# Moving the fp16 high/low split of the next pair's q and k from ScalarE and VectorE to GpSimd, with new ready semaphores

A Trainium2 kernel in raw Bass, reviewed for correctness before it was run.

## The reference

~~~python
import numpy as np
import jax
import jax.numpy as jnp
def _softmax(x, axis=-1):
    return jax.nn.softmax(x, axis=axis)
def _gelu(x):
    return jax.nn.gelu(x, approximate=True)
def _silu(x):
    return jax.nn.silu(x)
def _sigmoid(x):
    return jax.nn.sigmoid(x)
def _layernorm(x, axis=-1, eps=1e-05):
    m = jnp.mean(x, axis=axis, keepdims=True)
    v = jnp.var(x, axis=axis, keepdims=True)
    return (x - m) / jnp.sqrt(v + eps)
def _scatter_add(tgt, idx, src, axis=0):
    return tgt.at[idx].add(src)
def _segment_sum(src, seg, n):
    return jax.ops.segment_sum(src, seg, n)
kernel_name = 'mk_audio_tower_d1_tok_aud1d768_r4_af593a'
def setup_inputs(seed: int=0):
    np.random.seed(seed)
    _w = jnp.asarray
    def _rec_inputs():
        import jax
        import jax.numpy as jnp
        _rk = jax.random.key(seed)
        x = 8.9527e-05 + 1.00009 * jax.random.normal(jax.random.fold_in(_rk, 1), (4, 120000), jnp.float32)
        return x
    x = _rec_inputs()
    def _L0_tok_setup():
        import jax, jax.numpy as jnp
        import numpy as np
        from jax import lax
        CONV_LAYERS = [(128, 10, 5), (128, 3, 2), (128, 3, 2), (128, 3, 2), (128, 3, 2), (128, 2, 2)]
        NUM_GROUPS = 32
        EPS = 1e-05
        EMBED_DIM = 192
        def _block(x, cw, cb, gw, gb, stride):
            y = lax.conv_general_dilated(x, cw, (stride,), 'VALID', dimension_numbers=('NCH', 'OIH', 'NCH'))
            y = y + cb[None, :, None]
            B, C, T = y.shape
            yg = y.reshape(B, NUM_GROUPS, C // NUM_GROUPS * T)
            mu = yg.mean(axis=-1, keepdims=True)
            var = yg.var(axis=-1, keepdims=True)
            yn = ((yg - mu) * lax.rsqrt(var + EPS)).reshape(B, C, T)
            yn = yn * gw[None, :, None] + gb[None, :, None]
            return jax.nn.gelu(yn)
        def _forward(x, conv_params, pw, pb):
            h = x[:, None, :]
            for (cw, cb, gw, gb), (_, _, s) in zip(conv_params, CONV_LAYERS):
                h = _block(h, cw, cb, gw, gb, s)
            h = jnp.transpose(h, (0, 2, 1))
            return jnp.einsum('bfc,ec->bfe', h, pw) + pb
        key = jax.random.key(seed)
        ks = jax.random.split(key, 16)
        inp = {'x': jax.random.normal(ks[0], (2, 80000), dtype=jnp.float32)}
        in_c = 1
        for li, (oc, k, s) in enumerate(CONV_LAYERS):
            lim = 1.0 / np.sqrt(in_c * k)
            inp[f'cw{li}'] = jax.random.uniform(jax.random.fold_in(ks[1], li), (oc, in_c, k), jnp.float32, -lim, lim)
            inp[f'cb{li}'] = jax.random.uniform(jax.random.fold_in(ks[2], li), (oc,), jnp.float32, -lim, lim)
            inp[f'gw{li}'] = jnp.ones((oc,), jnp.float32)
            inp[f'gb{li}'] = jnp.zeros((oc,), jnp.float32)
            in_c = oc
        lim = 1.0 / np.sqrt(128)
        inp['pw'] = jax.random.uniform(ks[3], (EMBED_DIM, 128), jnp.float32, -lim, lim)
        inp['pb'] = jax.random.uniform(ks[4], (EMBED_DIM,), jnp.float32, -lim, lim)
        return inp
    _L0_tok_all = _L0_tok_setup()
    _L0_tok_in = {k: v for k, v in _L0_tok_all.items() if k in ('cw0', 'cb0', 'gw0', 'gb0', 'cw1', 'cb1', 'gw1', 'gb1', 'cw2', 'cb2', 'gw2', 'gb2', 'cw3', 'cb3', 'gw3', 'gb3', 'cw4', 'cb4', 'gw4', 'gb4', 'cw5', 'cb5', 'gw5', 'gb5', 'pw', 'pb')}
    del _L0_tok_all
    def _L0_attn_setup():
        import jax, jax.numpy as jnp
        import numpy as np
        D_HEAD = 64
        IGNORE = -100000.0
        key = jax.random.key(seed)
        ks = jax.random.split(key, 5)
        B, S, D, H, M = (2, 512, 192, 12, D_HEAD)
        scale = 0.05
        return {'x': jax.random.normal(ks[0], (B, S, D), jnp.float32), 'W_Q': jax.random.normal(ks[1], (H, D, M), jnp.float32) * scale, 'b_Q': jnp.zeros((H, M), jnp.float32), 'W_K': jax.random.normal(ks[2], (H, D, M), jnp.float32) * scale, 'b_K': jnp.zeros((H, M), jnp.float32), 'W_V': jax.random.normal(ks[3], (H, D, M), jnp.float32) * scale, 'b_V': jnp.zeros((H, M), jnp.float32), 'W_O': jax.random.normal(ks[4], (H, M, D), jnp.float32) * scale, 'b_O': jnp.zeros((D,), jnp.float32)}
    _L0_attn_all = _L0_attn_setup()
    _L0_attn_in = {k: v for k, v in _L0_attn_all.items() if k in ('W_Q', 'b_Q', 'W_K', 'b_K', 'W_V', 'b_V', 'W_O', 'b_O')}
    del _L0_attn_all
    def _L0_ffn_setup():
        import jax, jax.numpy as jnp
        import numpy as np
        B, S, D, E = (8, 256, 192, 8)
        F = 4 * D
        key = jax.random.key(seed)
        ks = jax.random.split(key, 5)
        scale = 0.02
        x = jax.random.normal(ks[0], (B, S, D), jnp.float32)
        gate_w = jax.random.normal(ks[1], (D, E), jnp.float32) * scale
        gate_b = jnp.zeros((E,), jnp.float32)
        w1 = jax.random.normal(ks[2], (E, D, F), jnp.float32) * scale
        b1 = jnp.zeros((E, F), jnp.float32)
        w2 = jax.random.normal(ks[3], (E, F, D), jnp.float32) * scale
        b2 = jnp.zeros((E, D), jnp.float32)
        return {'x': x, 'gate_w': gate_w, 'gate_b': gate_b, 'w1': w1, 'b1': b1, 'w2': w2, 'b2': b2}
    _L0_ffn_all = _L0_ffn_setup()
    _L0_ffn_in = {k: v for k, v in _L0_ffn_all.items() if k in ('gate_w', 'gate_b', 'w1', 'b1', 'w2', 'b2')}
    del _L0_ffn_all
    return {'x': x, 'L0_tok_cw0': _L0_tok_in['cw0'], 'L0_tok_cb0': _L0_tok_in['cb0'], 'L0_tok_gw0': _L0_tok_in['gw0'], 'L0_tok_gb0': _L0_tok_in['gb0'], 'L0_tok_cw1': _L0_tok_in['cw1'], 'L0_tok_cb1': _L0_tok_in['cb1'], 'L0_tok_gw1': _L0_tok_in['gw1'], 'L0_tok_gb1': _L0_tok_in['gb1'], 'L0_tok_cw2': _L0_tok_in['cw2'], 'L0_tok_cb2': _L0_tok_in['cb2'], 'L0_tok_gw2': _L0_tok_in['gw2'], 'L0_tok_gb2': _L0_tok_in['gb2'], 'L0_tok_cw3': _L0_tok_in['cw3'], 'L0_tok_cb3': _L0_tok_in['cb3'], 'L0_tok_gw3': _L0_tok_in['gw3'], 'L0_tok_gb3': _L0_tok_in['gb3'], 'L0_tok_cw4': _L0_tok_in['cw4'], 'L0_tok_cb4': _L0_tok_in['cb4'], 'L0_tok_gw4': _L0_tok_in['gw4'], 'L0_tok_gb4': _L0_tok_in['gb4'], 'L0_tok_cw5': _L0_tok_in['cw5'], 'L0_tok_cb5': _L0_tok_in['cb5'], 'L0_tok_gw5': _L0_tok_in['gw5'], 'L0_tok_gb5': _L0_tok_in['gb5'], 'L0_tok_pw': _L0_tok_in['pw'], 'L0_tok_pb': _L0_tok_in['pb'], 'L0_attn_W_Q': _L0_attn_in['W_Q'], 'L0_attn_b_Q': _L0_attn_in['b_Q'], 'L0_attn_W_K': _L0_attn_in['W_K'], 'L0_attn_b_K': _L0_attn_in['b_K'], 'L0_attn_W_V': _L0_attn_in['W_V'], 'L0_attn_b_V': _L0_attn_in['b_V'], 'L0_attn_W_O': _L0_attn_in['W_O'], 'L0_attn_b_O': _L0_attn_in['b_O'], 'L0_ffn_gate_w': _L0_ffn_in['gate_w'], 'L0_ffn_gate_b': _L0_ffn_in['gate_b'], 'L0_ffn_w1': _L0_ffn_in['w1'], 'L0_ffn_b1': _L0_ffn_in['b1'], 'L0_ffn_w2': _L0_ffn_in['w2'], 'L0_ffn_b2': _L0_ffn_in['b2']}
def reference(x, L0_tok_cw0, L0_tok_cb0, L0_tok_gw0, L0_tok_gb0, L0_tok_cw1, L0_tok_cb1, L0_tok_gw1, L0_tok_gb1, L0_tok_cw2, L0_tok_cb2, L0_tok_gw2, L0_tok_gb2, L0_tok_cw3, L0_tok_cb3, L0_tok_gw3, L0_tok_gb3, L0_tok_cw4, L0_tok_cb4, L0_tok_gw4, L0_tok_gb4, L0_tok_cw5, L0_tok_cb5, L0_tok_gw5, L0_tok_gb5, L0_tok_pw, L0_tok_pb, L0_attn_W_Q, L0_attn_b_Q, L0_attn_W_K, L0_attn_b_K, L0_attn_W_V, L0_attn_b_V, L0_attn_W_O, L0_attn_b_O, L0_ffn_gate_w, L0_ffn_gate_b, L0_ffn_w1, L0_ffn_b1, L0_ffn_w2, L0_ffn_b2):
    import jax
    import jax.numpy as jnp
    def _L0_tok_ref(x, cw0, cb0, gw0, gb0, cw1, cb1, gw1, gb1, cw2, cb2, gw2, gb2, cw3, cb3, gw3, gb3, cw4, cb4, gw4, gb4, cw5, cb5, gw5, gb5, pw, pb):
        import jax, jax.numpy as jnp
        import numpy as np
        from jax import lax
        CONV_LAYERS = [(128, 10, 5), (128, 3, 2), (128, 3, 2), (128, 3, 2), (128, 3, 2), (128, 2, 2)]
        NUM_GROUPS = 32
        EPS = 1e-05
        EMBED_DIM = 192
        def _block(x, cw, cb, gw, gb, stride):
            y = lax.conv_general_dilated(x, cw, (stride,), 'VALID', dimension_numbers=('NCH', 'OIH', 'NCH'))
            y = y + cb[None, :, None]
            B, C, T = y.shape
            yg = y.reshape(B, NUM_GROUPS, C // NUM_GROUPS * T)
            mu = yg.mean(axis=-1, keepdims=True)
            var = yg.var(axis=-1, keepdims=True)
            yn = ((yg - mu) * lax.rsqrt(var + EPS)).reshape(B, C, T)
            yn = yn * gw[None, :, None] + gb[None, :, None]
            return jax.nn.gelu(yn)
        def _forward(x, conv_params, pw, pb):
            h = x[:, None, :]
            for (cw, cb, gw, gb), (_, _, s) in zip(conv_params, CONV_LAYERS):
                h = _block(h, cw, cb, gw, gb, s)
            h = jnp.transpose(h, (0, 2, 1))
            return jnp.einsum('bfc,ec->bfe', h, pw) + pb
        conv_params = [(cw0, cb0, gw0, gb0), (cw1, cb1, gw1, gb1), (cw2, cb2, gw2, gb2), (cw3, cb3, gw3, gb3), (cw4, cb4, gw4, gb4), (cw5, cb5, gw5, gb5)]
        return _forward(x, conv_params, pw, pb)
    def _L0_attn_ref(x, W_Q, b_Q, W_K, b_K, W_V, b_V, W_O, b_O):
        import jax, jax.numpy as jnp
        import numpy as np
        D_HEAD = 64
        IGNORE = -100000.0
        q = jnp.einsum('bqd,hdm->bqhm', x, W_Q) + b_Q
        k = jnp.einsum('bkd,hdm->bkhm', x, W_K) + b_K
        v = jnp.einsum('bkd,hdm->bkhm', x, W_V) + b_V
        scores = jnp.einsum('bqhm,bkhm->bhqk', q, k) / jnp.sqrt(jnp.asarray(D_HEAD, q.dtype))
        S = x.shape[1]
        causal = jnp.arange(S)[:, None] >= jnp.arange(S)[None, :]
        scores = jnp.where(causal[None, None, :, :], scores, jnp.asarray(IGNORE, scores.dtype))
        pattern = jax.nn.softmax(scores, axis=-1)
        z = jnp.einsum('bhqk,bkhm->bqhm', pattern, v)
        attn_out = jnp.einsum('bqhm,hmd->bqd', z, W_O) + b_O
        return attn_out
    def _L0_ffn_ref(x, gate_w, gate_b, w1, b1, w2, b2):
        import jax, jax.numpy as jnp
        import numpy as np
        B, S, D, E = (8, 256, 192, 8)
        F = 4 * D
        orig_shape = x.shape
        xt = x.reshape(-1, x.shape[-1])
        gates = jax.nn.softmax(xt @ gate_w + gate_b, axis=-1)
        expert_idx = jnp.argmax(gates, axis=-1)
        out = jnp.zeros_like(xt)
        n_experts = w1.shape[0]
        for e in range(n_experts):
            h = jax.nn.gelu(xt @ w1[e] + b1[e], approximate=False)
            y = h @ w2[e] + b2[e]
            out = jnp.where((expert_idx == e)[:, None], y, out)
        return out.reshape(orig_shape)
    h = _L0_tok_ref(x, L0_tok_cw0, L0_tok_cb0, L0_tok_gw0, L0_tok_gb0, L0_tok_cw1, L0_tok_cb1, L0_tok_gw1, L0_tok_gb1, L0_tok_cw2, L0_tok_cb2, L0_tok_gw2, L0_tok_gb2, L0_tok_cw3, L0_tok_cb3, L0_tok_gw3, L0_tok_gb3, L0_tok_cw4, L0_tok_cb4, L0_tok_gw4, L0_tok_gb4, L0_tok_cw5, L0_tok_cb5, L0_tok_gw5, L0_tok_gb5, L0_tok_pw, L0_tok_pb)
    h = h + _L0_attn_ref(_layernorm(h, axis=-1), L0_attn_W_Q, L0_attn_b_Q, L0_attn_W_K, L0_attn_b_K, L0_attn_W_V, L0_attn_b_V, L0_attn_W_O, L0_attn_b_O)
    h = h + _L0_ffn_ref(_layernorm(h, axis=-1), L0_ffn_gate_w, L0_ffn_gate_b, L0_ffn_w1, L0_ffn_b1, L0_ffn_w2, L0_ffn_b2)
    return h
_drawn_inputs = setup_inputs
def setup_inputs(seed=0):
    import zlib
    import numpy as np
    out = dict(_drawn_inputs(seed))
    spreads = {'L0_tok_gw0': (1.0, 0.2),
     'L0_tok_gb0': (0.0, 0.1),
     'L0_tok_gw1': (1.0, 0.2),
     'L0_tok_gb1': (0.0, 0.1),
     'L0_tok_gw2': (1.0, 0.2),
     'L0_tok_gb2': (0.0, 0.1),
     'L0_tok_gw3': (1.0, 0.2),
     'L0_tok_gb3': (0.0, 0.1),
     'L0_tok_gw4': (1.0, 0.2),
     'L0_tok_gb4': (0.0, 0.1),
     'L0_tok_gw5': (1.0, 0.2),
     'L0_tok_gb5': (0.0, 0.1),
     'L0_attn_b_Q': (0.0, 0.729),
     'L0_attn_b_K': (0.0, 0.8),
     'L0_attn_b_V': (0.0, 0.1),
     'L0_attn_b_O': (0.0, 0.1),
     'L0_ffn_gate_b': (0.0, 0.1),
     'L0_ffn_b1': (0.0, 0.1),
     'L0_ffn_b2': (0.0, 0.1)}
    factors = {}
    for name, (base, spread) in spreads.items():
        noise = np.random.default_rng([zlib.crc32(name.encode()), seed]).standard_normal(out[name].shape)
        drawn = base * np.exp(spread * noise) if base else spread * noise
        out[name] = jnp.asarray(drawn.astype(out[name].dtype))
    for name, factor in factors.items():
        out[name] = (out[name] * factor).astype(out[name].dtype)
    return out
~~~

## The kernel before

This version passed the check below.

Parts that the change does not touch are left out, as marked.

~~~python
from contextlib import ExitStack
import numpy as np
import concourse.bass as bass
from concourse import mybir
BATCH, SAMPLES = 4, 120000
COLS, PITCH = 125, 126
ROWS = [192, 96, 48, 24, 12, 6]
CONV_LAYERS, CH, GROUP = 6, 128, 4
TAPS0, STRIDE0 = 10, 5
PER_COL = SAMPLES // COLS
SUB, NBLK = 6, 32
WIN = STRIDE0 * (SUB - 1) + TAPS0
WSCALE = 64.0
BLK_STEP = SUB * STRIDE0
D, HEADS, DH, EXPERTS, FF = 192, 12, 64, 8, 768
D1 = D - 128
PAIRS = HEADS // 2
TOK = ROWS[5] * COLS
SEQ = TOK - 1
TT = -(-TOK // 128)
LASTM = TOK - 128 * (TT - 1)
TILES = BATCH * TT
SLOT_TILES = (BATCH * SEQ + EXPERTS * 127) // 128
EPS = 1e-5
SCALE = DH ** -0.5
MASKED = -8.0e5
ACT_ENGINE, DVE_ENGINE = "act", "dve"
def tile_rows(i):
    return LASTM if i == TT - 1 else 128
def tower_jobs():
# ... lines 31 to 34 left out
    for j in range(8):
        jobs += [("conv0", (j, i), (ACT_ENGINE,)) for i in range(3)]
        while t < ROWS[1] // 8 and min(16 * t + 16, ROWS[0] - 1) // 24 <= j - 1:
            jobs.append(("conv", (1, 8 * t, (4, 4)), (ACT_ENGINE,)))
            t += 1
    while t < ROWS[1] // 8:
        jobs.append(("conv", (1, 8 * t, (4, 4)), (ACT_ENGINE,)))
        t += 1
    jobs.append(("group", (1,), (DVE_ENGINE,)))
    for layer in range(2, CONV_LAYERS):
        r = 0
        while r < ROWS[layer]:
            cut = (3, 3) if layer == 5 else (4, 4) if ROWS[layer] - r >= 8 else (4,)
            jobs.append(("conv", (layer, r, cut), (ACT_ENGINE,)))
            r += sum(cut)
        jobs.append(("group", (layer,), (DVE_ENGINE,)))
    jobs += [("embed", (0,), (DVE_ENGINE,)), ("embed", (1,), (DVE_ENGINE,))]
    jobs += [("xtr", (0,), (DVE_ENGINE,)), ("xtr", (1,), (ACT_ENGINE,)), ("xtr", (2,), (DVE_ENGINE,))]
    jobs += [("q", (), (ACT_ENGINE, DVE_ENGINE)), ("k", (), (ACT_ENGINE, DVE_ENGINE)), ("v", (), (ACT_ENGINE,))]
    jobs += [("s", (k,), (ACT_ENGINE,)) for k in range(2)]
    return jobs
PROBS = 3
Z_AT = TT * 128
STEPS = 2 * TT
def pair_jobs(last):
    jobs = []
    for k in range(STEPS):
        ahead = k + 2
        if ahead < STEPS:
            jobs.append(("s", (ahead,), (ACT_ENGINE,)))
        elif ahead == STEPS + 1 and not last:
            jobs.append(("s", (STEPS,), (ACT_ENGINE,)))
        if k in (TT - 1, TT) and not last:
            jobs.append(("q" if k == TT - 1 else "k", (), (ACT_ENGINE, DVE_ENGINE)))
        jobs.append(("pt", (k,), (DVE_ENGINE, ACT_ENGINE) if k % TT >= 4 else (DVE_ENGINE,)))
        if k:
            jobs.append(("z", (k - 1,), (ACT_ENGINE,)))
    if not last:
        jobs.append(("s", (STEPS + 1,), (ACT_ENGINE,)))
    jobs.append(("z", (STEPS - 1,), (ACT_ENGINE,)))
    if not last:
        jobs.append(("v", (), (ACT_ENGINE,)))
    jobs.append(("zt", (), (DVE_ENGINE,)))
    return jobs
def post_jobs():
    return [("wo", (0,), (DVE_ENGINE,)), ("wo", (1,), (DVE_ENGINE,)),
            ("tr", (0,), (DVE_ENGINE,)), ("tr", (1,), (ACT_ENGINE,)),
            ("gate", (), (DVE_ENGINE,)), ("pad", (), (DVE_ENGINE,))]
def setup_jobs():
    return [("cwt", (1,), (DVE_ENGINE,)), ("cwt", (2,), (DVE_ENGINE,)), ("cwt", (3,), (DVE_ENGINE,)),
            ("cwt", (4,), (DVE_ENGINE,)), ("cwt", (5,), (DVE_ENGINE,)), ("cw0t", (), (ACT_ENGINE,)),
            ("pwt", (), (ACT_ENGINE,)), ("pad", (), (ACT_ENGINE,))]
SETUP, TOWER, PAIR, LAST_PAIR, POST, MOE = range(6)
JOBS = {SETUP: setup_jobs(), TOWER: tower_jobs(), PAIR: pair_jobs(False), LAST_PAIR: pair_jobs(True),
# ... lines 89 to 94 left out
PHASES = (SETUP, TOWER, PAIR, LAST_PAIR, POST)
# ... lines 96 to 106 left out
RING = {f: ring_positions(f) for f in PHASES}
# ... lines 108 to 113 left out
NORM_CHUNKS = {1: [9] + [8] * 10 + [7], 2: [9] + [8] * 4 + [7], 3: [9, 8, 7], 4: [9, 3], 5: [6]}
SPLITS = [(0, d) for d in range(24)] + [(l, c) for l in range(1, 5) for c in range(len(NORM_CHUNKS[l]))]
STAGES = 4
# ... lines 117 to 120 left out
COUNTS = {
    "ps_full": tuple(len(JOBS[f]) for f in PHASES),
    "act_freed": tuple(readers(f, ACT_ENGINE) for f in PHASES),
    "dve_freed": tuple(readers(f, DVE_ENGINE) for f in PHASES),
    "x_loaded": (32, 32, 0, 0, 0),
    "var_ready": (0, CONV_LAYERS + 1, 0, 0, 1),
    "rstd_ready": (0, CONV_LAYERS + 1, 0, 0, 1),
    "x_split": (1, 1, 0, 0, 0),
    "channel_stats": (0, CONV_LAYERS, 0, 0, 0),
    "affine_ready": (0, CONV_LAYERS, 0, 0, 0),
    "norm_done": (0, sum(len(c) for c in NORM_CHUNKS.values()), 0, 0, 0),
    "hi_done": (0, len(SPLITS), 0, 0, 0),
    "lo_dve": (0, sum(low_engine(*u) == DVE_ENGINE for u in SPLITS), 0, 0, 0),
    "lo_pool": (0, sum(low_engine(*u) == "pool" for u in SPLITS), 0, 0, 0),
    "halo_done": (0, 4, 0, 0, 0),
    "xn_ready": (0, 1, 0, 0, 1),
    "w_loaded": (288, 144, 144, 0, 0),
    "w_split": (1, 1, 1, 0, 0),
    "w_step": (1, 1, 1, 0, 0),
    "xn_high": (0, 1, 0, 0, 0),
    "head0_stacked": (0, 64, 64, 0, 0),
    "head1_stacked": (0, 64, 64, 0, 0),
    "smax_done": (0, 2, STEPS, STEPS - 2, 0),
    "rinv_ready": (0, 0, STEPS, STEPS, 0),
    "h1_ready": (0, 0, 0, 0, 1),
    "scratch_stored": (16, 0, 0, 0, 64),
    "dve_step": (7, 42, STEPS, STEPS - 2, 9),
}
def lows(engine, unit):
    return sum(low_engine(*u) == engine for u in SPLITS[:SPLITS.index(unit) + 1])
def split_unit_of(layer, row):
    if layer == 0:
        return (0, 3 * (row // 24) + 2)
    return (layer, next(c for c in range(len(NORM_CHUNKS[layer])) if row < sum(NORM_CHUNKS[layer][:c + 1])))
def at(sem, phase, k, b=None, pr=None):
    setup, *each = COUNTS[sem]
    tower, pair, last_pair, post = each
    before_last = tower + (PAIRS - 1) * pair
    if phase == SETUP:
# ... lines 160 to 166 left out
    return base + ({TOWER: 0, LAST_PAIR: before_last, POST: before_last + last_pair}[phase] + k)
def freed(phase, engine, n):
    return sum(engine in job[2] for job in JOBS[phase][:n + 1])
def norm_chunk_of(layer, row):
    before = sum(len(NORM_CHUNKS[i]) for i in range(1, layer))
    edge = 0
    for n, rows in enumerate(NORM_CHUNKS[layer]):
        edge += rows
        if row < edge:
            return before + n + 1
def job_index(phase, kind, args):
    return next(n for n, job in enumerate(JOBS[phase]) if job[0] == kind and job[1] == args)
def exp_done(phase, k):
# ... lines 180 to 186 left out
def audio_tower(nc, ins, out):
    fp32, fp16, bf16, i32 = mybir.dt.float32, mybir.dt.float16, mybir.dt.bfloat16, mybir.dt.int32
    ALU, ACT, AX = mybir.AluOpType, mybir.ActivationFunctionType, mybir.AxisListType
    h1_dram = nc.dram_tensor("h1_scratch", (TILES, 128, D), fp32, kind="Internal").ap()
    x2_dram = nc.dram_tensor("x2_scratch", (TILES, 128, D), fp32, kind="Internal").ap()
    xslot_dram = nc.dram_tensor("xslot_scratch", (SLOT_TILES * 128, D), fp32, kind="Internal").ap()
    yslot_dram = nc.dram_tensor("yslot_scratch", (SLOT_TILES * 128, D), fp32, kind="Internal").ap()
    ctx = ExitStack()
    with ctx:
        def sb(name, shape, dt=fp32):
            return ctx.enter_context(nc.sbuf_tensor(name, shape, dt))
        def sem(name):
            return ctx.enter_context(nc.semaphore(name))
# ... lines 200 to 253 left out
        STAGE = 8 * PITCH
        ARENA = H0 + Y1 + STAGES * STAGE
# ... lines 256 to 325 left out
        ps = ctx.enter_context(nc.psum_tensor("ps", [128, 8 * 512], fp32))
# ... lines 327 to 330 left out
        S = {name: sem(name) for name in COUNTS}
# ... lines 332 to 349 left out
        N_CONSTS = 15
        N_MOE_CONSTS = 10
# ... lines 352 to 368 left out
        def _(sp):
# ... lines 370 to 387 left out
            load(gw0[:, :], ins["L0_ffn_gate_w"][0:128, :])
            load(gw1[:, :], ins["L0_ffn_gate_w"][128:D, :])
            load(wo[:, :, :], ins["L0_attn_W_O"].rearrange("(a h) m d -> (h m) a d", h=2))
            for n, name in enumerate("QKV"):
                for hh in range(2):
                    load(bqkv[DH * hh:DH * hh + DH, n, :],
                         ins[f"L0_attn_b_{name}"].rearrange("(a h) m -> h m a", h=2)[hh, :, :])
            def load_pair(pr):
                for n, name in enumerate("QKV"):
                    w = ins[f"L0_attn_W_{name}"].rearrange("(a h) d m -> a d h m", h=2)
                    for buf, rows in ((wqkv0, (0, 128)), (wqkv1[0:D1], (128, D)), (wqkv1[D1:128], (128, D))):
                        if isinstance(pr, int):
                            src = w[pr, rows[0]:rows[1], :, :]
                        else:
                            src = w[bass.ds(pr, 1), rows[0]:rows[1], :, :].rearrange("a d h m -> (a d) h m")
                        sp.dma_start(buf[:, n, :].rearrange("p (h m) -> p h m", h=2), src
                                     ).then_inc(S["w_loaded"], 16)
            def stack_heads(phase, b, pr=None):
                wait(sp, "dve_freed", phase, freed(phase, DVE_ENGINE, job_index(phase, "k", ())), b, pr)
                for hh in range(2):
                    if hh == 1 and phase == PAIR:
                        wait(sp, "ps_full", phase, job_index(phase, "s", (STEPS - 1,)) + 1, b, pr)
                    rows = slice(DH * hh, DH * hh + DH)
                    for part in range(2):
                        half = slice(DH * part, DH * part + DH)
                        sp.dma_start(q_stack[half, hh, :], q_parts[rows, part, :]
                                     ).then_inc(S[f"head{hh}_stacked"], 16)
                        sp.dma_start(k_stack[half, hh, :, :], k_parts[rows, :, :]
                                     ).then_inc(S[f"head{hh}_stacked"], 16)
            load_pair(0)
            sp.wait_ge(S["w_split"], 1)
            load_pair(1)
            sp.wait_ge(pads_ready, 3)
            sp.dma_start(xslot_dram.rearrange("(t p) d -> p t d", p=128),
                         zeros[:, :].unsqueeze(1).to_broadcast([128, SLOT_TILES, D])).then_inc(S["scratch_stored"], 16)
            with sp.Fori(0, BATCH) as b:
                stack_heads(TOWER, b)
                wait(sp, "w_split", TOWER, 1, b)
                load_pair(2)
                with sp.Fori(0, PAIRS - 3) as pr:
                    stack_heads(PAIR, b, pr)
                    wait(sp, "w_split", PAIR, 1, b, pr)
                    load_pair(pr + 3)
                for pr in (PAIRS - 3, PAIRS - 2):
                    stack_heads(PAIR, b, pr)
                    wait(sp, "w_split", PAIR, 1, b, pr)
                    load_pair(pr + 3 - PAIRS)
                wait(sp, "h1_ready", POST, 1, b)
                for src, dst in ((h, h1_dram), (xn, x2_dram)):
                    full = dst[bass.ds(b * TT, TT - 1), :, :].rearrange("t p d -> p t d")
                    sp.dma_start(full, src[:, 0:TT - 1, :]).then_inc(S["scratch_stored"], 16)
                    last = dst[bass.ds(b * TT + TT - 1, 1), 0:LASTM, :].rearrange("t p d -> p t d")
                    sp.dma_start(last, src[0:LASTM, TT - 1:TT, :]).then_inc(S["scratch_stored"], 16)
# ... lines 441 to 482 left out
        def _(pool):
            steps = [0]
            def const(ins_, wait_last=True):
                steps[0] += 1
                ins_.then_inc(consts_ready, 1)
                if wait_last:
                    pool.wait_ge(consts_ready, steps[0])
            g = nc.gpsimd
            for m in (ident, ident_h, ident_b):
# ... lines 492 to 509 left out
            def load_samples(b):
                x = ins["x"][b:b + 1, :] if isinstance(b, int) else ins["x"][bass.ds(b, 1), :]
                rows = x.rearrange("a (p n) -> (a p) n", n=PER_COL)
                pool.dma_start(xa[0:COLS, 0:PER_COL], rows).then_inc(S["x_loaded"], 16)
                pool.dma_start(xa[0:COLS - 1, PER_COL:PER_COL + STRIDE0], rows[1:COLS, 0:STRIDE0]
                               ).then_inc(S["x_loaded"], 16)
            def split_weights(phase, b=None, pr=None):
                wait(pool, "w_loaded", phase, 144 if phase == SETUP else 0, b, pr)
                if phase != SETUP:
                    wait(pool, "ps_full", phase, job_index(phase, "v", ()) + 1, b, pr)
                times = wscale_col[:, :].unsqueeze(2).to_broadcast([128, 3, 128])
                g.tensor_tensor(w0_parts[:, 0, :, :], wqkv0[:, :, :], times, ALU.mult)
                g.tensor_tensor(w1_high[:, :, :], wqkv1[:, :, :], times, ALU.mult)
                g.tensor_tensor(wqkv0[:, :, :], wqkv0[:, :, :], times, ALU.mult)
                g.tensor_tensor(wqkv1[:, :, :], wqkv1[:, :, :], times, ALU.mult).then_inc(S["w_step"], 1)
                wait(pool, "w_step", phase, 1, b, pr)
                g.tensor_tensor(w0_parts[:, 1, :, :], wqkv0[:, :, :], w0_parts[:, 0, :, :], ALU.subtract)
                g.tensor_tensor(w1_low[:, :, :], wqkv1[0:D1, :, :], w1_high[0:D1, :, :], ALU.subtract
                                ).then_inc(S["w_split"], 1)
            pool.wait_ge(S["x_split"], 1)
            load_samples(0)
            split_weights(SETUP)
            with pool.Fori(0, BATCH) as b:
                def low_parts(layer):
                    for unit in SPLITS:
                        if unit[0] == layer and low_engine(*unit) == "pool":
                            wait(pool, "hi_done", TOWER, SPLITS.index(unit) + 1, b)
                            src, high, low = split_views(*unit)
                            g.tensor_tensor(low, src, high, ALU.subtract).then_inc(S["lo_pool"], 1)
                for n in range(CONV_LAYERS):
                    wait(pool, "var_ready", TOWER, n + 1, b)
                    g.tensor_tensor(tmp[:, 2:3], tmp[:, 1:2], neg_half[:, 0:1], ALU.pow
                                    ).then_inc(S["rstd_ready"], 1)
                    if n == 0:
                        wait(pool, "x_split", TOWER, 1, b)
                        wait(pool, "ps_full", TOWER, job_index(TOWER, "taps", ()) + 1, b)
                        load_samples((b + 1) & (BATCH - 1))
                    low_parts(n)
                for phase, k in ((TOWER, CONV_LAYERS + 1), (POST, 1)):
                    wait(pool, "var_ready", phase, k, b)
                    g.tensor_tensor(lnr[:, :], lnv[:, :], neg_half[:, 0:TT], ALU.pow
                                    ).then_inc(S["rstd_ready"], 1)
                    if phase == TOWER:
                        split_weights(TOWER, b)
                        with pool.Fori(0, PAIRS - 1) as pr:
                            split_weights(PAIR, b, pr)
            wait(pool, "ps_full", MOE, 0)
            wait(pool, "scratch_stored", MOE, 0)
            steps[0] = 0
            def moe_const(ins_):
                steps[0] += 1
                ins_.then_inc(moe_consts, 1)
                pool.wait_ge(moe_consts, steps[0])
            moe_const(g.memset(ones, 1.0))
            moe_const(g.memset(before, 1.0))
            moe_const(g.affine_select(out=before, in_=before, compare_op=ALU.is_gt, fill=0.0, base=0,
                                      pattern=[[1, 128]], channel_multiplier=-1))
            moe_const(g.memset(segment, 1.0))
            moe_const(g.memset(segment.rearrange("p (e t) -> p e t", t=TILES)[:, :, 0:1], 0.0))
            moe_const(g.iota(edges, pattern=[[128, TILES]], base=0, channel_multiplier=0,
                             allow_small_or_imprecise_dtypes=True))
            moe_const(g.iota(tile_ids, pattern=[[1, 32]], base=0, channel_multiplier=0,
                             allow_small_or_imprecise_dtypes=True))
            moe_const(g.memset(xe1[D1:D1 + 1, :], 1.0))
            moe_const(g.memset(counts, 0.0))
            moe_const(g.memset(tiles_end, 0.0))
            assert steps[0] == N_MOE_CONSTS
            pool.wait_ge(slots_ready, 1)
            pool.wait_ge(tokens_loaded, 16 * 4 * BATCH)
            for t in range(TILES):
                rows = SEQ - 128 * (TT - 1) if t % TT == TT - 1 else 128
                pool.indirect_dma_start(out=xslot_dram,
                                        out_offset=bass.IndirectOffsetOnAxis(ap=slots[0:rows, t:t + 1], axis=0),
                                        in_=x2[0:rows, t, :], in_offset=None).then_inc(scattered, 16)
            pool.wait_ge(y_stored, 16 * SLOT_TILES)
            for t in range(TILES):
                rows = SEQ - 128 * (TT - 1) if t % TT == TT - 1 else 128
# ... lines 587 to 590 left out
        def _(act):
# ... lines 592 to 596 left out
            for g, n, kind, args in jobs_of(SETUP):
                wait(act, "ps_full", SETUP, n + 1)
                if kind == "cw0t":
                    src = bank(g, 0).bitcast(fp16)[0:3 * WIN, 0:SUB * CH].rearrange("p (m c) -> p m c", m=SUB)
                    a.activation(cw0f[:, :], bank(g, 1)[0:TAPS0, 0:CH], ACT.Copy)
                    a.activation(cw0t[:, :, :], src, ACT.Copy).then_inc(S["act_freed"], 1)
                elif kind == "pwt":
                    a.activation(pwt[:, :], bank(g, 0)[:, 0:D], ACT.Copy).then_inc(S["act_freed"], 1)
                else:
                    a.activation(spare[:, 0:1], bank(g, 0)[:, 0:1], ACT.Copy).then_inc(S["act_freed"], 1)
            def normalise(layer, b):
                wait(act, "affine_ready", TOWER, layer + 1, b)
                r = 0
                for rows in NORM_CHUNKS[layer]:
# ... lines 611 to 615 left out
                    a.activation(dst, src, ACT.Gelu_apprx_tanh, bias=affine[:, 1:2], scale=affine[:, 0:1]
                                 ).then_inc(S["norm_done"], 1)
                    r += rows
            def attention_job(phase, g, n, kind, args, b, pr=None):
                if kind == "s":
                    (k,) = args
                    i, k_ = k % TT, k % STEPS
                    m = tile_rows(i)
                    if phase != TOWER:
                        wait(act, "ps_full", phase, transposed_before(phase, k - PROBS), b, pr)
                    wait(act, "smax_done", phase, k + 1 if phase == TOWER else k - 1, b, pr)
                    a.activation(prob[k % PROBS][0:m, 0:128 * i + m], slot(g)[0:m, 0:128 * i + m], ACT.Exp,
                                 bias=nmax[0:m, k_:k_ + 1], scale=SCALE, accum_out=rsum[0:m, k_:k_ + 1]
                                 ).then_inc(S["act_freed"], 1)
                    return
                wait(act, "ps_full", phase, n + 1, b, pr)
                if kind in ("q", "k"):
                    if phase == PAIR:
                        wait(act, "head1_stacked", phase, 0, b, pr)
                    dst, w = (q_parts, 0) if kind == "q" else (k_parts, 1)
                    src = slot(g).rearrange("p (k n) -> p k n", k=2)[:, :, 0:TOK // 2]
                    bias = bqkv[:, w, 0:1] if phase == TOWER else bqkv[:, w, bass.ds(pr + 1, 1)]
                    full = q_full if kind == "q" else k_full
                    a.activation(full.rearrange("p (k n) -> p k n", k=2), src, ACT.Identity, bias=bias,
                                 scale=1.0 / WSCALE)
                    a.activation(dst[:, 0, :].rearrange("p (k n) -> p k n", k=2), src, ACT.Identity, bias=bias,
                                 scale=1.0 / WSCALE).then_inc(S["act_freed"], 1)
                elif kind == "v":
                    src = slot(g).rearrange("p (t c) -> p t c", c=128)
                    a.activation(vt[:, 0:TT, :], src[:, 0:TT, :], ACT.Copy, scale=1.0 / WSCALE
                                 ).then_inc(S["act_freed"], 1)
                elif kind == "pt":
                    (k,) = args
                    i = k % TT
                    m = tile_rows(i)
                    src = slot(g).rearrange("p (t c) -> p t c", c=128)
                    if i == 4:
                        a.activation(probt[k % 2][:, 4, 0:m], src[:, 4, 0:m], ACT.Copy
                                     ).then_inc(S["act_freed"], 1)
                    else:
                        a.activation(probt[k % 2][:, 4:6, 0:m], src[:, 4:6, 0:m], ACT.Copy
                                     ).then_inc(S["act_freed"], 1)
                else:
                    assert kind == "z"
                    (k,) = args
                    i, hh = k % TT, k // TT
                    m = tile_rows(i)
                    wait(act, "rinv_ready", phase, k + 1, b, pr)
                    a.activation(z[0:m, i, DH * hh:DH * hh + DH], slot(g)[0:m, Z_AT:Z_AT + DH], ACT.Copy,
                                 scale=rinv[0:m, k:k + 1]).then_inc(S["act_freed"], 1)
            with act.Fori(0, BATCH) as b:
                layer = 0
                for g, n, kind, args in jobs_of(TOWER):
                    if kind == "conv":
                        if args[0] > 1 and args[1] == 0:
                            normalise(args[0] - 1, b)
                        layer, r, cut = args
                        wait(act, "ps_full", TOWER, n + 1, b)
                        rows = cut[0]
                        dst = ys[layer][:, r * PITCH:(r + sum(cut)) * PITCH]
                        src = slot(g).rearrange("p (k n) -> p k n", k=2)[:, 0:len(cut), 0:rows * PITCH]
                        a.activation(dst.rearrange("p (k n) -> p k n", k=len(cut)), src, ACT.Identity,
                                     scale=1.0 / WSCALE).then_inc(S["act_freed"], 1)
                    elif kind == "conv0":
                        j, i = args
                        if args == (0, 0):
                            wait(act, "affine_ready", TOWER, 1, b)
                            wait(act, "scratch_stored", TOWER, 0, b)
                        wait(act, "ps_full", TOWER, n + 1, b)
                        piece = 3 * j + i
                        if piece >= STAGES:
                            before_ = (0, piece - STAGES)
                            wait(act, "hi_done", TOWER, SPLITS.index(before_) + 1, b)
                            if low_engine(*before_) == DVE_ENGINE:
                                wait(act, "lo_dve", TOWER, lows(DVE_ENGINE, before_), b)
                            else:
                                wait(act, "lo_pool", TOWER, lows("pool", before_), b)
                        src = slot(g).rearrange("p (m n) -> p m n", m=2)[:, :, 0:4 * PITCH]
                        a.activation(stage[:, piece % STAGES, :].rearrange("p (m n) -> p m n", m=2), src,
                                     ACT.Gelu_apprx_tanh,
                                     bias=affine[:, 1:2], scale=affine[:, 0:1]).then_inc(S["act_freed"], 1)
                    elif kind in ("q", "k", "v", "s"):
                        attention_job(TOWER, g, n, kind, args, b)
                    else:
                        assert kind == "xtr"
                        if layer == 5:
                            normalise(5, b)
                            layer = None
                        wait(act, "ps_full", TOWER, n + 1, b)
                        a.activation(xt_parts[:, args[0], :], bank(g, 0).bitcast(fp16)[:, 0:TOK], ACT.Copy
                                     ).then_inc(S["act_freed"], 1)
                with act.Fori(0, PAIRS - 1) as pr:
                    for g, n, kind, args in jobs_of(PAIR):
# ... lines 709 to 711 left out
                for g, n, kind, args in jobs_of(POST):
                    wait(act, "ps_full", POST, n + 1, b)
                    a.activation(xnt1[0:D1, 0:TOK], slot(g)[0:D1, 0:TOK], ACT.Copy).then_inc(S["act_freed"], 1)
            def expert_tile(j):
                act.wait_ge(hid_full, j + 1)
                src = slot(1).rearrange("p (k n) -> p k n", k=2)[:, :, 0:FF // 2]
                a.activation(hid.rearrange("p (k n) -> p k n", k=2), src, ACT.Gelu).then_inc(hid_taken, 1)
                act.wait_ge(hidt_full, j + 1)
                a.activation(hidt[:, 4:6, :], bank(2, 1)[:, 0:256].rearrange("p (c t) -> p c t", c=2), ACT.Copy
                             ).then_inc(hidt_taken_act, 1)
# ... lines 722 to 725 left out
        def _(dve):
# ... lines 727 to 759 left out
            for n, (kind, args, who) in enumerate(JOBS[SETUP]):
# ... lines 761 to 767 left out
                v.scalar_tensor_tensor(out=cwt[l][:, 1, :, :], in0=src, scalar=WSCALE, in1=cwt[l][:, 0, :, :],
                                       op0=ALU.mult, op1=ALU.subtract).then_inc(S["dve_freed"], 1)
            leave()
            def group_stats(layer, pieces, b):
# ... lines 772 to 775 left out
                v.scalar_tensor_tensor(out=ms[:, 1:2], in0=ms[:, 0:1], scalar=ms[:, 0:1], in1=mv[:, 1:2],
                                       op0=ALU.mult, op1=ALU.add).then_inc(S["channel_stats"], 1)
            def group_affine(layer, g, n, b):
                wait(dve, "ps_full", TOWER, n + 1, b)
                ins_ = v.tensor_copy(gm[:, :], bank(g, 0)[:, 0:2])
                ins_.then_inc(S["dve_freed"], 1)
                dve.wait_ge(S["dve_freed"], at("dve_freed", TOWER, freed(TOWER, DVE_ENGINE, n), b))
                step(v.scalar_tensor_tensor(out=tmp[:, 0:1], in0=gm[:, 0:1], scalar=gm[:, 0:1], in1=gm[:, 1:2],
                                            op0=ALU.mult, op1=ALU.subtract))
# ... lines 785 to 820 left out
            def take_token_rows(g, part, in1, last_inc=True):
# ... lines 822 to 826 left out
                else:
                    v.tensor_tensor(h[:, 4, :], bank(g, 0)[:, 0:D], in1(4, 1, 128), ALU.add)
                    last = v.tensor_tensor(h[0:LASTM, 5, :], bank(g, 0)[0:LASTM, D:2 * D], in1(5, 1, LASTM),
                                           ALU.add)
                last.then_inc(S["dve_freed"], 1)
            def halo(layer, b):
                r = ROWS[layer] * PITCH
# ... lines 834 to 836 left out
            def split(unit, b):
                src, high, low = split_views(*unit)
                n = SPLITS.index(unit) + 1
                v.tensor_copy(high, src).then_inc(S["hi_done"], 1)
                if low_engine(*unit) == DVE_ENGINE:
                    dve.wait_ge(S["hi_done"], at("hi_done", TOWER, n, b))
                    v.tensor_tensor(low, src, high, ALU.subtract).then_inc(S["lo_dve"], 1)
            def wait_split(unit, b):
                wait(dve, "hi_done", TOWER, SPLITS.index(unit) + 1, b)
                for engine, name in ((DVE_ENGINE, "lo_dve"), ("pool", "lo_pool")):
                    if lows(engine, unit):
                        wait(dve, name, TOWER, lows(engine, unit), b)
            def attention_job(phase, n, kind, args, b, pr=None):
                g = slot_of(phase, n)
                wait(dve, "ps_full", phase, n + 1, b, pr)
                if kind in ("q", "k"):
                    wait(dve, "act_freed", phase, freed(phase, ACT_ENGINE, n), b, pr)
                    full, dst = (q_full, q_parts) if kind == "q" else (k_full, k_parts)
                    v.tensor_tensor(dst[:, 1, :], full, dst[:, 0, :], ALU.subtract).then_inc(S["dve_freed"], 1)
                elif kind == "s":
                    (k,) = args
                    i, k_ = k % TT, k % STEPS
                    m = tile_rows(i)
                    step(v.reduce_max(smax[0:m, k_:k_ + 1], slot(g)[0:m, 0:128 * i + m], AX.X))
                    v.tensor_scalar(nmax[0:m, k_:k_ + 1], smax[0:m, k_:k_ + 1], -SCALE, None, ALU.mult
                                    ).then_inc(S["smax_done"], 1)
                elif kind == "pt":
                    (k,) = args
                    i = k % TT
                    m = tile_rows(i)
                    src = slot(g).rearrange("p (t c) -> p t c", c=128)
                    w = min(i + 1, 4)
                    v.tensor_copy(probt[k % 2][:, 0:w, 0:m], src[:, 0:w, 0:m]).then_inc(S["dve_freed"], 1)
                    wait(dve, "act_freed", phase, exp_done(phase, k), b, pr)
                    v.reciprocal(rinv[0:m, k:k + 1], rsum[0:m, k:k + 1]).then_inc(S["rinv_ready"], 1)
                else:
                    assert kind == "zt"
                    a = PAIRS - 1 if pr is None else pr
                    dst = zt[:, a, 0:TOK] if pr is None else zt[:, bass.ds(a, 1), 0:TOK].rearrange("p a t -> p (a t)")
                    bias = bqkv[:, 2, a:a + 1] if pr is None else bqkv[:, 2, bass.ds(a, 1)]
                    v.tensor_scalar(dst, slot(g)[:, 0:TOK], bias, None, ALU.add).then_inc(S["dve_freed"], 1)
            last_bn = [None]
            with dve.Fori(0, BATCH) as b:
# ... lines 880 to 889 left out
                for n, (kind, args, who) in enumerate(JOBS[TOWER]):
                    g = n
                    if kind == "xt":
# ... lines 893 to 896 left out
                        dst = xt[:, half * i:half * i + half, :].rearrange("p (k n) c -> p k (n c)", k=2)
                        v.tensor_copy(dst, src).then_inc(S["dve_freed"], 1)
                    elif kind in ("gram", "taps"):
                        wait(dve, "ps_full", TOWER, n + 1, b)
                        dst, m = (gram, WIN) if kind == "gram" else (tap_sums, TAPS0)
                        v.tensor_copy(dst[:, 0:m], bank(g, 0)[0:m, 0:m])
                        v.tensor_copy(dst[:, m:m + 1], bank(g, 1)[0:m, 0:1]).then_inc(S["dve_freed"], 1)
                    elif kind == "chan":
                        wait(dve, "ps_full", TOWER, n + 1, b)
# ... lines 906 to 909 left out
                        v.tensor_tensor(quad[:, :], bank(g, 0)[:, 0:TAPS0], cw0n[:, :], ALU.mult
                                        ).then_inc(S["dve_freed"], 1)
                        dve.wait_ge(S["dve_freed"], at("dve_freed", TOWER, freed(TOWER, DVE_ENGINE, n), b))
                        step(v.reduce_sum(mv[:, 0:1], quad[:, :], AX.X))
                        step(v.scalar_tensor_tensor(out=tmp[:, 0:1], in0=ms[:, 0:1], scalar=2.0, in1=bias,
# ... lines 915 to 919 left out
                    elif kind == "conv0":
                        wait(dve, "act_freed", TOWER, freed(TOWER, ACT_ENGINE, n), b)
                        split((0, 3 * args[0] + args[1]), b)
                    elif kind == "group":
# ... lines 924 to 937 left out
                    elif kind == "conv":
                        layer, r, cut = args
                        if layer == 1 and r == 0:
                            wait_split((0, 0), b)
                            halo(0, b)
                        wait(dve, "act_freed", TOWER, freed(TOWER, ACT_ENGINE, n), b)
                        rows = ys[layer].rearrange("p (r c) -> p r c", c=PITCH)
                        for c in cut:
# ... lines 946 to 953 left out
                    elif kind == "embed":
# ... lines 955 to 957 left out
                        if args[0] == 1:
                            dve.wait_ge(S["dve_freed"], at("dve_freed", TOWER, freed(TOWER, DVE_ENGINE, n), b))
                            layernorm()
                    elif kind == "xtr" and DVE_ENGINE in who:
                        wait(dve, "ps_full", TOWER, n + 1, b)
                        v.tensor_copy(xt_parts[:, args[0], :], bank(g, 0).bitcast(fp16)[:, 0:TOK]
                                      ).then_inc(S["dve_freed"], 1)
                    elif kind in ("q", "k", "s"):
                        attention_job(TOWER, n, kind, args, b)
# ... lines 967 to 979 left out
                for n, (kind, args, who) in enumerate(JOBS[POST]):
# ... lines 981 to 984 left out
                    if kind == "wo":
# ... lines 986 to 991 left out
                        if args[0] == 1:
                            dve.wait_ge(S["dve_freed"], at("dve_freed", POST, freed(POST, DVE_ENGINE, n), b))
                            layernorm()
                            wait(dve, "xn_ready", POST, 1, b)
                            v.memset(spare[:, 2:3], 0.0).then_inc(S["h1_ready"], 1)
                    elif kind == "tr":
                        v.tensor_copy(xnt0[:, 0:TOK], slot(g)[:, 0:TOK]).then_inc(S["dve_freed"], 1)
                    elif kind == "gate":
                        src = bank(g, 0)[:, 0:TT * EXPERTS].rearrange("p (t e) -> p t e", e=EXPERTS)
                        v.tensor_tensor(logits[:, 0:TT - 1, :], src[:, 0:TT - 1, :],
                                        gate_b[:, :].unsqueeze(1).to_broadcast([128, TT - 1, EXPERTS]), ALU.add)
                        v.tensor_tensor(logits[0:LASTM, TT - 1, :], src[0:LASTM, TT - 1, :], gate_b[0:LASTM, :],
                                        ALU.add).then_inc(S["dve_freed"], 1)
                        dve.wait_ge(S["dve_freed"], at("dve_freed", POST, freed(POST, DVE_ENGINE, n), b))
                        step(v.reduce_max(best[:, :], logits[:, :, :], AX.X))
# ... lines 1007 to 1401 left out
_INS = (["x"] + [f"L0_tok_{p}{l}" for l in range(CONV_LAYERS) for p in ("cw", "cb", "gw", "gb")]
        + ["L0_tok_pw", "L0_tok_pb"] + [f"L0_attn_{p}_{q}" for q in "QKVO" for p in ("W", "b")]
        + ["L0_ffn_gate_w", "L0_ffn_gate_b", "L0_ffn_w1", "L0_ffn_b1", "L0_ffn_w2", "L0_ffn_b2"])
def kernel(**inputs):
# ... lines 1406 to 1409 left out
    for name in _INS:
        a = np.ascontiguousarray(inputs[name])
        arrays[f"in_{name}"] = a
        args[name] = nc.dram_tensor(f"in_{name}", a.shape, mybir.dt.from_np(a.dtype), kind="ExternalInput").ap()
    out = nc.dram_tensor("out", (BATCH, SEQ, D), mybir.dt.float32, kind="ExternalOutput").ap()
# ... lines 1415 to 1418 left out
~~~

## The change

The projections q and k are held as an fp16 high part plus an fp16 low part. During the pair loop, ScalarE now writes only the fp32 copy, and a new GpSimd routine `split_next` makes both parts, which takes one activation off ScalarE and one subtraction off VectorE per tensor. The tower keeps the ScalarE/VectorE split for pair 0. A shared `parts_ready` semaphore tells the stacking DMAs that the parts are complete, and tells ScalarE that `q_full` and `k_full` may be overwritten.

~~~diff
--- before.py
+++ after.py
@@ -49,9 +49,9 @@
             r += sum(cut)
         jobs.append(("group", (layer,), (DVE_ENGINE,)))
     jobs += [("embed", (0,), (DVE_ENGINE,)), ("embed", (1,), (DVE_ENGINE,))]
     jobs += [("xtr", (0,), (DVE_ENGINE,)), ("xtr", (1,), (ACT_ENGINE,)), ("xtr", (2,), (DVE_ENGINE,))]
-    jobs += [("q", (), (ACT_ENGINE, DVE_ENGINE)), ("k", (), (ACT_ENGINE, DVE_ENGINE)), ("v", (), (ACT_ENGINE,))]
+    jobs += [("q", (), (ACT_ENGINE,)), ("k", (), (ACT_ENGINE,)), ("v", (), (ACT_ENGINE,))]
     jobs += [("s", (k,), (ACT_ENGINE,)) for k in range(2)]
     return jobs
 PROBS = 3
 Z_AT = TT * 128
@@ -64,9 +64,9 @@
             jobs.append(("s", (ahead,), (ACT_ENGINE,)))
         elif ahead == STEPS + 1 and not last:
             jobs.append(("s", (STEPS,), (ACT_ENGINE,)))
         if k in (TT - 1, TT) and not last:
-            jobs.append(("q" if k == TT - 1 else "k", (), (ACT_ENGINE, DVE_ENGINE)))
+            jobs.append(("q" if k == TT - 1 else "k", (), (ACT_ENGINE,)))
         jobs.append(("pt", (k,), (DVE_ENGINE, ACT_ENGINE) if k % TT >= 4 else (DVE_ENGINE,)))
         if k:
             jobs.append(("z", (k - 1,), (ACT_ENGINE,)))
     if not last:
@@ -137,8 +137,11 @@
     "w_loaded": (288, 144, 144, 0, 0),
     "w_split": (1, 1, 1, 0, 0),
     "w_step": (1, 1, 1, 0, 0),
     "xn_high": (0, 1, 0, 0, 0),
+    "q_high": (0, 0, 1, 0, 0),
+    "k_high": (0, 0, 1, 0, 0),
+    "parts_ready": (0, 1, 1, 0, 0),
     "head0_stacked": (0, 64, 64, 0, 0),
     "head1_stacked": (0, 64, 64, 0, 0),
     "smax_done": (0, 2, STEPS, STEPS - 2, 0),
     "rinv_ready": (0, 0, STEPS, STEPS, 0),
@@ -402,9 +405,9 @@
                             src = w[bass.ds(pr, 1), rows[0]:rows[1], :, :].rearrange("a d h m -> (a d) h m")
                         sp.dma_start(buf[:, n, :].rearrange("p (h m) -> p h m", h=2), src
                                      ).then_inc(S["w_loaded"], 16)
             def stack_heads(phase, b, pr=None):
-                wait(sp, "dve_freed", phase, freed(phase, DVE_ENGINE, job_index(phase, "k", ())), b, pr)
+                wait(sp, "parts_ready", phase, 1, b, pr)
                 for hh in range(2):
                     if hh == 1 and phase == PAIR:
                         wait(sp, "ps_full", phase, job_index(phase, "s", (STEPS - 1,)) + 1, b, pr)
                     rows = slice(DH * hh, DH * hh + DH)
@@ -525,8 +528,17 @@
                 wait(pool, "w_step", phase, 1, b, pr)
                 g.tensor_tensor(w0_parts[:, 1, :, :], wqkv0[:, :, :], w0_parts[:, 0, :, :], ALU.subtract)
                 g.tensor_tensor(w1_low[:, :, :], wqkv1[0:D1, :, :], w1_high[0:D1, :, :], ALU.subtract
                                 ).then_inc(S["w_split"], 1)
+            def split_next(b, pr):
+                wait(pool, "head1_stacked", PAIR, 0, b, pr)
+                once = ones_col[:, :].to_broadcast([128, TOK])
+                for kind, full, parts in (("q", q_full, q_parts), ("k", k_full, k_parts)):
+                    wait(pool, "act_freed", PAIR, freed(PAIR, ACT_ENGINE, job_index(PAIR, kind, ())), b, pr)
+                    g.tensor_tensor(parts[:, 0, :], full, once, ALU.mult).then_inc(S[f"{kind}_high"], 1)
+                    wait(pool, f"{kind}_high", PAIR, 1, b, pr)
+                    last = g.tensor_tensor(parts[:, 1, :], full, parts[:, 0, :], ALU.subtract)
+                last.then_inc(S["parts_ready"], 1)
             pool.wait_ge(S["x_split"], 1)
             load_samples(0)
             split_weights(SETUP)
             with pool.Fori(0, BATCH) as b:
@@ -551,8 +563,9 @@
                                     ).then_inc(S["rstd_ready"], 1)
                     if phase == TOWER:
                         split_weights(TOWER, b)
                         with pool.Fori(0, PAIRS - 1) as pr:
+                            split_next(b, pr)
                             split_weights(PAIR, b, pr)
             wait(pool, "ps_full", MOE, 0)
             wait(pool, "scratch_stored", MOE, 0)
             steps[0] = 0
@@ -630,16 +643,17 @@
                     return
                 wait(act, "ps_full", phase, n + 1, b, pr)
                 if kind in ("q", "k"):
                     if phase == PAIR:
-                        wait(act, "head1_stacked", phase, 0, b, pr)
+                        wait(act, "parts_ready", phase, 0, b, pr)
                     dst, w = (q_parts, 0) if kind == "q" else (k_parts, 1)
                     src = slot(g).rearrange("p (k n) -> p k n", k=2)[:, :, 0:TOK // 2]
                     bias = bqkv[:, w, 0:1] if phase == TOWER else bqkv[:, w, bass.ds(pr + 1, 1)]
                     full = q_full if kind == "q" else k_full
+                    if phase == TOWER:
+                        a.activation(dst[:, 0, :].rearrange("p (k n) -> p k n", k=2), src, ACT.Identity, bias=bias,
+                                     scale=1.0 / WSCALE)
                     a.activation(full.rearrange("p (k n) -> p k n", k=2), src, ACT.Identity, bias=bias,
-                                 scale=1.0 / WSCALE)
-                    a.activation(dst[:, 0, :].rearrange("p (k n) -> p k n", k=2), src, ACT.Identity, bias=bias,
                                  scale=1.0 / WSCALE).then_inc(S["act_freed"], 1)
                 elif kind == "v":
                     src = slot(g).rearrange("p (t c) -> p t c", c=128)
                     a.activation(vt[:, 0:TT, :], src[:, 0:TT, :], ACT.Copy, scale=1.0 / WSCALE
@@ -851,9 +865,11 @@
                 wait(dve, "ps_full", phase, n + 1, b, pr)
                 if kind in ("q", "k"):
                     wait(dve, "act_freed", phase, freed(phase, ACT_ENGINE, n), b, pr)
                     full, dst = (q_full, q_parts) if kind == "q" else (k_full, k_parts)
-                    v.tensor_tensor(dst[:, 1, :], full, dst[:, 0, :], ALU.subtract).then_inc(S["dve_freed"], 1)
+                    last = v.tensor_tensor(dst[:, 1, :], full, dst[:, 0, :], ALU.subtract)
+                    if kind == "k":
+                        last.then_inc(S["parts_ready"], 1)
                 elif kind == "s":
                     (k,) = args
                     i, k_ = k % TT, k % STEPS
                     m = tile_rows(i)
~~~

## The check

The check is the build for the chip, then a run in the instruction-level simulator with its race detector on. The run must end, and the outputs must be finite and agree with the reference within bounds. The ways it can end:

A. it passes
B. a data race: two accesses to the same memory (SBUF, PSUM or DRAM) that nothing orders, a PSUM bank conflict among them
C. a semaphore race: a wait that different increments can meet, or an increment or clear that is not ordered with a wait and can change what the wait sees
D. deadlock or hang: instructions wait on each other for ever, whether the build finds the cycle, the simulator stops, or the run times out
E. NaN or inf turns up in an output or on the way
F. wrong values: finite, but they differ from the reference by more than the check allows
G. a read of memory that was never written or still holds another tile's data, or an access out of bounds
H. the build refuses the kernel: no space, an operand or instruction that the hardware rules do not allow, or a check of the builder such as low-precision accumulation
I. the chip stops the program with an error

## The review, before the run

**Counts.** `parts_ready` is (0, 1, 1, 0, 0). In TOWER, VectorE increments it once, on k only. In each of the five PAIR trips, GpSimd increments it once, on the last k subtraction. For batch b the tower value is 6b+1 and trip pr reaches 6b+2+pr. `q_high` and `k_high` rise once per PAIR trip and only GpSimd waits on them. `dve_freed` is derived from `JOBS`, so removing `DVE_ENGINE` lowers it by two in TOWER and in PAIR. The new VectorE code no longer increments it for q or k, so the two agree.

**q_full and k_full.** ScalarE writes them and GpSimd reads them after `wait(pool, "act_freed", PAIR, freed(...))`. The increment sits on the `full` activation, now last in both phases. ScalarE overwrites them in the next trip only after `wait(act, "parts_ready", phase, 0, b, pr)`. That value comes from the last k subtraction, which follows the q reads in engine order. Safe.

**q_parts and k_parts reused while DMAs read them.** `split_next` waits for `head1_stacked` only, but overwrites all 128 partitions, including rows that the head-0 DMAs read. The missing head-0 wait is covered. The q `act_freed` follows ScalarE's `ps_full` wait for q. PE reaches q only after score jobs that use head 0 of the current stack, and those need `head0_stacked`. Safe through that chain.

**Next batch's tower.** ScalarE writes the high parts with no direct wait. The last GpSimd split leads through `parts_ready`, the stacking DMAs, PE's last-pair scores and `ps_full` to ScalarE. VectorE then waits on `act_freed`. Ordered.

**Stack overwrite.** SP used to wait on `dve_freed` through k. `parts_ready` still implies ScalarE's k, hence PE past k. In the job list, k follows score TT+2, so all head-0 scores are done. The second head keeps its `ps_full` wait on score STEPS-1.

**Two engines increment `parts_ready`.** The tower increment is seen by SP before the DMAs that GpSimd waits for. The last pair increment precedes the next tower's through PE. ScalarE's waits in trip pr precede GpSimd's increment in that trip, because it needs the k `act_freed`. No wait can be met by a competing increment.

**Deadlock.** GpSimd runs `split_next` before `split_weights(PAIR)`. PE's q and k in trip pr need the previous `w_split`, already issued. Scores STEPS and STEPS+1 need the stack, which needs `parts_ready` but not this trip's `w_split`. The v job then releases `split_weights`. SP waits for the previous `w_split` before the next stack, and GpSimd provides it first. No cycle.

**Same-engine hazard on GpSimd.** The low part reads the high part just written. `wait(pool, f"{kind}_high", PAIR, 1, b, pr)` separates the two, as the Trainium skill's GPSIMD page requires when another core's output may be read; here it also satisfies a strict checker.

**PSUM.** GpSimd touches only SBUF. VectorE never read the q and k slots, so dropping it from the readers loses no bank protection.

**Numerics.** Multiplying fp32 by one and rounding to fp16 gives the same high part up to rounding, and low is still full minus high. Mixed fp32/part operands already occur in `split_weights`.

**Least trust.** VectorE's PAIR loop is not shown. The tower selects q, k and s by kind. If the pair loop also selected by kind, VectorE would still subtract there, race with GpSimd on `[:, 1, :]` and add a second `parts_ready`. A filter on `who` plus s is the natural form, since z and v must be skipped, and the unguarded `if kind == "k"` fits it. `ones_col` is also defined out of sight; it must be [128, 1], filled with one before the loop. `q_full` may be a view of a shared arena, but every later tower or post write is behind the PE chain above.

Chances: A 0.81, B 0.07, C 0.03, D 0.03, E 0.01, F 0.02, G 0.01, H 0.02, I 0.00.

Forecast: A

## The result

The version passed the check.

## Which parts matter

Each of these was run through the same check:

- the change without its part at lines 406 to 406 (from `wait(sp, "dve_freed", phase, freed(phase, DVE_ENGINE, job_index(phase,`) of the kernel before: failed with a data race ("RaceCondition: Single-core race (core 0) / WRITE(arena) without proper synchronization with prior op READ(arena) that updates head0_stacked to 16, but this WRITE only waited on head0_stacked >= 0. The prior op is SDMA packets on HWDGE queue of SP (qSPDynamicHW) engines 0,1,2,3,4,5,6,7,8,9,10,11,12,13,14,15 (#57 on engine 0). / Prior Instruction I-121 :  SP DMACopy wait:S[dve_freed]>=R[SP_tmp_118] out=[dt.float16@arena_set+19734:[[81144, 64], [1, 750]]] in=[dt.float16@arena_set+16734:[[81144, 64], [1, 750]]] queue=qSPDynamicHW mode=Copy oob_is_err=True cc")
- the change without its part at lines 529 to 555 (from `pool.wait_ge(S["x_split"], 1)`) of the kernel before: deadlocked ("DeadlockException: Deadlock detected! / simulate(): machine quiescent with 18 timeline(s) still parked — deadlock: /   core 0 I-1397: parked on DeviceAcquire { device: Engine { engine: Activation, component: WAIT_STAGE }, role: OTHER, parts: DeviceParts { mask: 65535, mode: 0 } }")
- the change without its part at lines 634 to 634 (from `wait(act, "head1_stacked", phase, 0, b, pr)`) of the kernel before: passed the check

## Why

The split moved to another engine, so the edges that ran through VectorE's `dve_freed` for the q and k jobs had to be drawn again. The full change passed, and three runs with a part left out show which edges carry weight.

**SP's wait for finished parts.** After the change the q and k jobs no longer list `DVE_ENGINE`, so `freed(phase, DVE_ENGINE, job_index(phase, "k", ()))` counts only earlier VectorE jobs. The value still resolves but no longer covers the parts. With the old wait kept, the run failed with a data race: a WRITE to the arena against a DMA that "updates head0_stacked to 16".

That DMA reads 64 partitions of 750 elements, which is `TOK` = 6 × 125. Sixteen is the first increment of that semaphore, so by the order in `stack_heads` it is the q high-part copy of head 0 in the first tower. The message does not print the writing engine. ScalarE's tower write `a.activation(dst[:, 0, :]...` is the likely one. `wait(sp, "parts_ready", phase, 1, b, pr)` closes this.

**Who supplies parts_ready.** Its counts are (0, 1, 1, 0, 0). VectorE gives one per tower on k, and GpSimd gives one per pair trip at the end of `split_next`, so a batch has 1 + 5. SP calls `stack_heads` once for the tower and 3 + 2 times for the pairs, which also makes six.

Without `split_next` the run deadlocked. In code order, SP's `stack_heads(PAIR, b, pr)` of the first trip needs `parts_ready` at 2, while the tower has given 1. The increment that SP waits for is in GpSimd's pair loop, and with that part gone nothing gives it. The printed parked Activation instruction cannot be matched to a line. It may stand behind the missing stack.

**Reuse of q_full and k_full.** ScalarE waits for `wait(act, "parts_ready", phase, 0, b, pr)`, which the previous k subtraction raises after the q reads on the same engine. The run that kept `head1_stacked` here also passed. The stacking DMAs are issued after SP's `parts_ready` wait, so the old wait implies the new one. The swap is a relaxation: in PAIR, ScalarE no longer writes `q_parts` or `k_parts`, so it need not wait for the DMAs that read them.

**Overwriting the parts.** `split_next` waits for `head1_stacked` and not for `head0_stacked`. With TT = 6, the q job follows score 7 and the k job follows score 8, while head 0 is scores 0 to 5. PE's use of the head-0 stack therefore precedes ScalarE's q copy, whose `act_freed` GpSimd waits for. PE's own lines are left out above, and dropping either edge was not run.

**High before low on GpSimd.** `wait(pool, f"{kind}_high", PAIR, 1, b, pr)` orders the subtraction after the multiply that wrote the high part. Leaving it out was not run.

**Numerics.** In `split_next` the high part is `full` times one stored in fp16, and the low part is `full` minus that stored value. Both parts come from the same fp32 number, and the outputs stayed within bounds.

**Slips that were not run.** An increment on q as well as on k would let SP stack before k was split. Leaving `DVE_ENGINE` in the q and k job tuples would make later `dve_freed` waits expect increments that never come.

The evidence does not settle whether the `head1_stacked` wait in `split_next` is needed, or what the PE and VectorE pair-loop lines look like.

## On a chip

The pass says nothing about speed: the Trainium skill's GPSIMD page measures a two-input elementwise op at about twice VectorE's time and says GpSimd shares its SBUF interfaces with VectorE, so moving work there may or may not shorten the pair loop. The fp16 rounding of the GpSimd multiply on silicon is likewise untested by anything shown.

## The review in hindsight

The forecast was right. The deciding steps were the count of `parts_ready` (one from VectorE in the tower, one from GpSimd per pair trip), which the review made, and SP's wait on it before the DMAs, which the review treated under the stack overwrite and not as the guard on the parts themselves. The run that kept SP's old wait raced, and the run without `split_next` deadlocked, so SP's new wait and GpSimd's increments are both needed.

The review also found that `split_next` omits a head-0 wait and closed it through the score order. The full run reported no race there, but no run takes out a link of that chain, and it rests partly on PE lines that are left out above.

The review presents `wait(act, "parts_ready", phase, 0, b, pr)` as the guard on `q_full`, which is correct. It did not compare it with the wait it replaced. The order of `stack_heads`, where the DMAs follow SP's `parts_ready` wait, shows that the old `head1_stacked` wait implies the new one, and the run that kept it passed.

## What to carry to other kernels

When work moves to another engine, find every wait that counted the old engine's increments. A count derived from a job table can still resolve to a valid number while no longer covering the data, and here that gave a race. Count the new semaphore's producers per phase and per trip against its waiters, since a missing producer can deadlock, as it did here. Before calling a replaced wait essential, check whether the old one already implies the new.
